# A change to a kernel

A Trainium2 kernel in raw Bass. Each change is traced through the code before it is run; then its result is given, and at the end why.

## The inputs

From the reference program:

~~~python
kernel_name = 'mk_seq_preln_d1_jaxref_r4_e9ffb5'
~~~

The reference program's inputs, by name, type and shape:

~~~text
L0_attn_x: float32 [2, 2048, 256]
L0_attn_Wq: float32 [256, 256]
L0_attn_bq: float32 [256]
L0_attn_Wk: float32 [256, 256]
L0_attn_bk: float32 [256]
L0_attn_Wv: float32 [256, 256]
L0_attn_bv: float32 [256]
L0_attn_Wo: float32 [256, 256]
L0_attn_bo: float32 [256]
L0_attn_decay_params: float32 [16, 2]
L0_attn_mix_weights: float32 [16, 2]
L0_ffn_W1: float32 [1024, 256]
L0_ffn_b1: float32 [1024]
L0_ffn_W2: float32 [256, 1024]
L0_ffn_b2: float32 [256]
~~~

## The kernel

This version passes the check below. Parts that the changes do not touch are left out, as marked.

~~~python
from contextlib import ExitStack
import concourse.bass as bass
from concourse import mybir
F32 = mybir.dt.float32
F16 = mybir.dt.float16
ALU = mybir.AluOpType
ACT = mybir.ActivationFunctionType
AX = mybir.AxisListType
P = 128
BATCH, SEQ, EMBED = 2, 2048, 256
HEADS, HEAD_DIM, DECAYS = 16, 16, 2
FF = 4 * EMBED
EC = EMBED // P
FC = FF // P
BLOCKS = SEQ // P
PAIRS = HEADS // 2
STEPS = BATCH * PAIRS
# ... lines 18 to 21 left out
LEVELS = (1024, 512, 256, 128)
RAW = len(LEVELS)
ROWS = DECAYS * HEAD_DIM
STACK = 3 * ROWS
MAXROWS = 2
SCALE = 32.0
W_SCALE = 64.0
MAXUNIT = 1024.0
LN_EPS = 1e-5
Q_EPS = 1e-5
QUADS = 16
# ... lines 33 to 55 left out
class PairBuilder:
    CHUNKS = 2 * (RAW + 1)
# ... lines 58 to 67 left out
    def load(self, sp, pair):
        half = P // 2
        q_rows = self.scr["q"].rearrange("n b m (h r) t -> (b m h) r n t", r=ROWS)[pair]
        sp.dma_start(self.qk[0:half], q_rows).then_inc(self.qk_in, QUADS)
# ... lines 72 to 111 left out
    def multiply(self, c):
        level, side = self.at(c)
        self.nc.gpsimd.tensor_tensor(self.source(c), self.half_view(self.qk[:], level, side),
                                     self.factors(level, side), ALU.mult).then_inc(self.decayed_ready, 1)
    def cast(self, act, c, builds):
        level, side = self.at(c)
        if level < RAW:
            act.wait_ge(self.decayed_ready, (self.CHUNKS - 2) * builds + c - 1)
        self.nc.scalar.copy(self.half_view(self.hi[:, level], level, side), self.source(c)).then_inc(self.hi_ready, 1)
    def rest(self, eng, ops, c, builds):
        level, side = self.at(c)
        eng.wait_ge(self.hi_ready, self.CHUNKS * builds + c + 1)
        ops.tensor_tensor(self.half_view(self.lo[:, level], level, side), self.source(c),
                                     self.half_view(self.hi[:, level], level, side), ALU.subtract).then_inc(self.lo_ready, 1)
def token_block(nc, a, keep, builder, scr):
    ident, wot = keep["ident"], keep["wot"]
    with ExitStack() as ctx:
        def sb(name, shape, dt=F32):
            return ctx.enter_context(nc.sbuf_tensor(name, shape, dt))
        def sem(name):
            return ctx.enter_context(nc.semaphore(name))
# ... lines 133 to 225 left out
        def _(pool):
# ... lines 227 to 237 left out
            nc.gpsimd.tensor_copy(keep["ident16"][:], ident[:])
# ... lines 239 to 277 left out
            pool.wait_ge(builder.qk_in, builder.loaded(0))
            for c in range(2, builder.CHUNKS):
                if c >= 4:
                    pool.wait_ge(builder.lo_ready, c - 1)
                builder.multiply(c)
        @block.vector
        def _(dve):
# ... lines 285 to 289 left out
            def x_hat_of(g, u):
                taken = [0]
                def step(ins):
                    taken[0] += 1
                    ins.then_inc(dve_step, 1)
                    dve.wait_ge(dve_step, DVE_STEPS * g + taken[0])
# ... lines 296 to 298 left out
            def x_t_of(g, u):
                dve.wait_ge(xt_act, g + 2)
                dve.wait_ge(qk_done, 4 * g + 4)
                nc.vector.tensor_tensor(xt_lo[:, u], turn[:], xt_hi[:, u], ALU.subtract).then_inc(xt_dve, 1)
# ... lines 303 to 309 left out
            nc.vector.tensor_tensor(mix_w[:], mix_w[:], mix_m[:].broadcast_to([P, 2, DECAYS]),
                                    ALU.subtract).then_inc(mix_diff, 1)
            nc.vector.tensor_scalar(mix_h[:], mix_h[:], mix_hm[:, 0:1], None, ALU.subtract).then_inc(mix_diff, 1)
# ... lines 313 to 318 left out
            nc.vector.tensor_scalar(mix_h[:], mix_h[:], mix_hm[:, 0:1], None, ALU.mult).then_inc(mix_ready, 1)
            first(nc.vector.tensor_tensor(mix_w[:], mix_w[:], mix_m[:].broadcast_to([P, 2, DECAYS]), ALU.mult))
            nc.vector.tensor_scalar(kbias[:], k_bias_in[:], SCALE, None, ALU.mult)
            nc.vector.tensor_scalar(bv_all[:], bv_all[:], W_SCALE, None, ALU.mult)
            first(nc.vector.tensor_scalar(qscale[:], mix_w[:], SCALE, None, ALU.mult))
            first(nc.vector.tensor_tensor(qbias[:], qscale[:], q_bias_in[:].unsqueeze(2).broadcast_to([P, 2, DECAYS]),
                                          ALU.mult))
            first(nc.vector.tensor_scalar(qscale[:], qscale[:], 1.0 / W_SCALE, None, ALU.mult))
            x_t_of(0, 0)
            for k, m in enumerate((2, 1, 0)):
                dve.wait_ge(w_taken, k + 1)
                nc.vector.scalar_tensor_tensor(out=w_lo[:, m].rearrange("p c f -> p (c f)"), in0=qk_bank[:, m],
                                               scalar=W_SCALE, in1=w_hi[:, m].rearrange("p c f -> p (c f)"),
                                               op0=ALU.mult, op1=ALU.subtract).then_inc(w_lo_ready, 1)
            x_hat_of(1, 1)
            dve.wait_ge(ones_done, 2)
            def body(g, u, more, rests=()):
                dve.wait_ge(stored[u], STORES * QUADS * (g // 2 + 1))
                for h in range(2):
                    dve.wait_ge(v_done, 2 * g + h + 1)
                    nc.vector.tensor_tensor(
                        v_out[:, u, :, 2 * h:2 * h + 2, 0:HEAD_DIM].rearrange("p h t d -> p t h d"),
                        v_bank[:, h].rearrange("p (t h d) -> p t h d", t=2, d=HEAD_DIM),
                        bv_all[:].rearrange("p (h d) -> p h d", d=HEAD_DIM).unsqueeze(1)
                        .broadcast_to([P, 2, HEADS, HEAD_DIM]), ALU.add).then_inc(v_taken, 1)
# ... lines 344 to 347 left out
                for m in range(2):
                    dve.wait_ge(qk_done, 4 * g + m + 9)
                    nc.vector.tensor_scalar(k_out[:, u, m], qk_bank[:, m], SCALE / W_SCALE, kbias[:, m:m + 1],
                                            ALU.mult, ALU.add).then_inc(k_taken, 1)
                for c in rests:
                    builder.rest(dve, nc.vector, c, 0)
# ... lines 354 to 361 left out
        def _(act):
            act.dma_start(decay_h[:], a["decay"]).then_inc(small_in, QUADS)
            act.dma_start(mix_h[:], a["mix"]).then_inc(small_in, QUADS)
            for m in range(2):
                src = bass.AP(a["mix"].tensor, m * 8 * DECAYS, [[DECAYS, 8], [0, HEAD_DIM], [1, DECAYS]])
                act.dma_start(mix_w[:, m, :], src).then_inc(small_in, QUADS)
# ... lines 368 to 371 left out
            for name, tile in (("bo", keep["bo_all"]), ("b2", keep["b2_all"])):
                act.dma_start(tile[:], bass.AP(a[name].tensor, 0, [[0, P], [1, EMBED]])).then_inc(later_in, QUADS)
            act.dma_start(keep["b1_col"][:], a["b1"].rearrange("(c p) -> p c", p=P),
# ... lines 375 to 378 left out
            def x_t_of(g, u):
                act.wait_ge(turned, g + 2)
                act.wait_ge(qk_done, 4 * g + 4)
                nc.scalar.copy(xt_hi[:, u], turn[:]).then_inc(xt_act, 1)
# ... lines 383 to 389 left out
            for k, m in enumerate((2, 1, 0, 3)):
                act.wait_ge(w_turned, k + 1)
                if m == 3:
                    nc.scalar.copy(wot[:].rearrange("p c f -> p (c f)"), qk_bank[:, m]).then_inc(w_taken, 1)
# ... lines 394 to 397 left out
            def body(g, u, more, casts=()):
# ... lines 399 to 402 left out
                for c in casts:
                    if c == 0:
                        act.wait_ge(builder.qk_in, builder.loaded(0))
                    builder.cast(act, c, 0)
# ... lines 407 to 420 left out
            for c in (8, 9):
                builder.cast(act, c, 0)
            act.wait_ge(later_in, 3 * QUADS)
        @block.tensor
        def _(pe):
            def turn_x(g, u):
# ... lines 427 to 429 left out
                for c in range(EC):
                    for t in range(TILES):
                        last = nc.tensor.transpose(turn[:, c, t * P:(t + 1) * P], x[:, u, t, c * P:(c + 1) * P], ident[:])
                last.then_inc(turned, 1)
            def turn_w(m):
                for ec in range(EC):
                    for fc in range(EC):
                        src = wo_turned if m == 3 else wn[:, m]
                        last = nc.tensor.transpose(qk_bank[:, m, (ec * EC + fc) * P:(ec * EC + fc + 1) * P],
                                                   src[:, fc, ec * P:(ec + 1) * P], ident[:])
# ... lines 440 to 451 left out
            def body(g, u, more):
# ... lines 453 to 457 left out
                for t in range(TILES):
                    for j, (c, x_part, w_part) in enumerate(parts):
                        last = nc.tensor.matmul(v_bank[:, t // 2, (t % 2) * EMBED:(t % 2 + 1) * EMBED],
                                                x_part[:, u, c, t * P:(t + 1) * P], w_part[:, 2, c],
                                                start=(j == 0), stop=(j == len(parts) - 1), skip_group_check=True)
# ... lines 463 to 475 left out
            for_groups(pe, body)
SLOTS = BLOCKS * 2
UNIT_SLOTS = BLOCKS // 2
UNITS = 4
# ... lines 480 to 491 stand in the diff
def ring_item(slot, k):
    turns = sum(1 for s in range(min(slot, 0), max(slot, 0)) if s % UNIT_SLOTS == TURN_SLOT and s >= 1 - UNIT_SLOTS)
# ... lines 494 to 499 stand in the diff
    for level, hs in enumerate(LEVELS):
        mate = (at // hs) ^ 1
        for col in range(mate * hs, (mate + 1) * hs, min(hs, 512)):
            parts.append((level, col, min(hs, 512)))
    parts.append((RAW, at, P))
    return [p for p in parts if side is None or p[1] // HALF == side]
def attention_block(nc, a, keep, builder, scr):
    ident = keep["ident"]
    with ExitStack() as ctx:
        def sb(name, shape, dt=F32):
            return ctx.enter_context(nc.sbuf_tensor(name, shape, dt))
        def sem(name):
            return ctx.enter_context(nc.semaphore(name))
        q_stack = [sb(f"q_stack{h}", [STACK + MAXROWS, 2, RAW + 1, HALF], F16) for h in range(2)]
        k_stack = [sb(f"k_stack{h}", [STACK + MAXROWS, RAW + 1, SEQ], F16) for h in range(2)]
        probs = sb("probs", [P, 4, HALF])
        diag = [sb(f"diag{h}", [P, BLOCKS, P]) for h in range(2)]
        mask = [sb(f"mask{h}", [P, P]) for h in range(2)]
# ... lines 518 to 526 stand in the diff
        abs_sum = sb("abs_sum", [P, 2])
        cut = sb("cut", [P, 2])
        neg_cut = sb("neg_cut", [P, 2])
        heads_out = sb("heads_out", [P, 2, 512])
        tile = [ctx.enter_context(nc.psum_tensor(f"tile{t}", [P, 2, 512], F32)) for t in range(2)]
        ring = ctx.enter_context(nc.psum_tensor("ring", [P, RING, 512], F32))
        acc = ctx.enter_context(nc.psum_tensor("acc", [P, 512], F32))
        tile_full = sem("tile_full")
        exp_done = sem("exp_done")
        probs_used = sem("probs_used")
        ring_full = sem("ring_full")
        ring_free = sem("ring_free")
# ... lines 539 to 547 stand in the diff
        k_in = [[sem(f"k_in{h}_{x}") for x in range(2)] for h in range(2)]
        q_in = [[[sem(f"q_in{h}_{half}_{x}") for x in range(2)] for half in range(2)] for h in range(2)]
        mask_in = [sem(f"mask_in{h}") for h in range(2)]
        v_in = [sem(f"v_in{h}") for h in range(2)]
        qk_in, lo_ready = builder.qk_in, builder.lo_ready
# ... lines 553 to 557 left out
        LO_ROWS = RAW * UNIT_SLOTS
        CHUNKS = builder.CHUNKS
        PART_DMAS = 3
        w_rows = builder.w_rows()
        ternary, below = builder.ternary(), builder.below()
# ... lines 563 to 574 stand in the diff
                row = (2 * k + h) * ROWS
                hi, lo = builder.hi, builder.lo
                for j, part in enumerate((hi, lo, hi) if k else (hi, hi, lo)):
                    src = part[row:row + ROWS, level:level + count, first:first + columns]
                    if k:
                        dst = k_stack[h][j * ROWS:(j + 1) * ROWS, level:level + count, first:first + columns]
                    elif columns == HALF:
                        dst = q_stack[h][j * ROWS:(j + 1) * ROWS, first // HALF, level:level + count, :]
                    else:
                        dst = q_stack[h][j * ROWS:(j + 1) * ROWS, :, level]
                    sp.dma_start(dst, src).then_inc(done, QUADS)
            def load_raw(h, builds):
                sp.wait_ge(lo_ready, CHUNKS * (builds - 1) + 2)
                for k in range(2):
                    load_part(h, k, raw_in[h], RAW, 1, 0, SEQ)
            def load_q(h, half, x):
                load_part(h, 0, q_in[h][half][x], 2 * x, 2, half * HALF, HALF)
            def load_k(h, x):
                load_part(h, 1, k_in[h][x], 2 * x, 2, 0, SEQ)
            def load_v(h, pair):
                sp.dma_start(v_ones[h][:], scr["v"].rearrange("b (h s) p k c -> (b h) s p k c", s=2)[pair, h]
                             ).then_inc(v_in[h], QUADS)
# ... lines 597 to 604 stand in the diff
                sp.wait_ge(acc_free, UNITS * i + u + 2)
                h, half = u // 2, u % 2
                row = (i // PAIRS) * HEADS + i * 2 + (half * HEADS + h)
                sp.dma_start(scr["out"].rearrange("b f h r t -> (b f h) r t")[row], heads_out[:, u % 2]
# ... lines 609 to 615 left out
            for x in range(2):
                load_q(0, 1, x)
            load_v(0, 0)
            load_raw(1, 1)
# ... lines 620 to 626 stand in the diff
                    load_k(1, x)
                    load_q(1, 1, x)
                sp.wait_ge(acc_free, UNITS * i + 1)
# ... lines 630 to 636 stand in the diff
                        sp.dma_start(w_rows[m].rearrange("p (c e) -> p c e", c=chunks),
                                     a[name].rearrange("(c p) e -> p c e", p=P)).then_inc(ffn_w_in, QUADS)
                if more:
                    sp.wait_ge(blocks_seen, SLOTS * i + BLOCKS + 1)
                    load_mask(0, i + 1)
                    load_raw(0, i + 2)
                store_out(i, 0)
# ... lines 644 to 650 stand in the diff
                    sp.wait_ge(lo_ready, CHUNKS * (i + 2))
                    load_q(0, 0, 1)
                    load_k(0, 1)
                    for x in range(2):
                        load_q(0, 1, x)
# ... lines 656 to 662 stand in the diff
                    sp.wait_ge(blocks_seen, SLOTS * i + 2 * BLOCKS + 1)
                    load_mask(1, i + 1)
                    load_raw(1, i + 2)
                store_out(i, 2)
# ... lines 667 to 673 stand in the diff
            for h in range(2):
                sp.wait_ge(out_stored[h], (2 * STEPS + 1) * QUADS)
                sp.wait_ge(mask_in[h], QUADS * STEPS)
                sp.wait_ge(raw_in[h], 2 * PART_DMAS * QUADS * STEPS)
                for done in (*q_in[h][0], *q_in[h][1], *k_in[h]):
                    sp.wait_ge(done, PART_DMAS * QUADS * STEPS)
                sp.wait_ge(v_in[h], QUADS * STEPS)
            sp.wait_ge(qk_in, builder.loaded(STEPS - 1))
            sp.wait_ge(rows_in, QUADS * UNITS * STEPS)
        @block.gpsimd
        def _(pool):
            def free(c, builds):
                if c == 2:
                    pool.wait_ge(qk_in, builder.loaded(builds))
                pool.wait_ge(lo_ready, CHUNKS * builds + max(c - 1, 2))
            def diag_minus_max(h, half, count):
                pool.wait_ge(max_ready, count)
# ... lines 691 to 698 stand in the diff
                        if kind == "product":
                            free(c, i + 1)
                            builder.multiply(c)
# ... lines 702 to 707 stand in the diff
            def cast(c, builds):
                if c == 0:
                    act.wait_ge(qk_in, builder.loaded(builds))
                    for h in range(2):
                        act.wait_ge(raw_in[h], 2 * PART_DMAS * QUADS * builds)
                level, side = builder.at(c)
                if side == 0 and level in (0, 2):
                    for h in range(2):
                        for done in (q_in[h][0][level // 2], q_in[h][1][level // 2], k_in[h][level // 2]):
                            act.wait_ge(done, PART_DMAS * QUADS * builds)
                builder.cast(act, c, builds)
            act.sem_inc(acc_free, 1)
            for h in range(2):
                act.sem_inc(out_stored[h], QUADS)
            act.wait_ge(unit_ready, 1)
            for h in range(2):
# ... lines 724 to 755 stand in the diff
        @block.vector
        def _(dve):
            def ring_bank(n):
                return ring[:, n % RING]
            def max_block(slot, b, i, o=0):
                h, q = b // BLOCKS % 2, b % BLOCKS
                out = part_max[:, b // UNIT_SLOTS % 2, b % UNIT_SLOTS]
                for k in range(ITEMS):
                    n = ring_item(slot, k)
                    if q == 0 and k == ITEMS - 1:
                        dve.wait_ge(mask_in[h], QUADS * (i + 1 + b // SLOTS))
                    dve.wait_ge(ring_full, RING_STEP * o + n + AHEAD_ITEMS + 1)
                    if k < ITEMS - 1:
                        nc.vector.tensor_reduce(out[:, k:k + 1], ring_bank(n), AX.X, ALU.max).then_inc(ring_free, 1)
                        continue
                    nc.vector.tensor_reduce(out[:, 3:4], ring_bank(n)[:, 0:3 * P], AX.X,
                                            ALU.max).then_inc(blocks_seen, 1)
# ... lines 773 to 795 stand in the diff
                                        apply_absolute_value=True).then_inc(sums_ready, 1)
            def make_ternary():
                dve.wait_ge(total_ready, 1)
                nc.vector.tensor_scalar(cut[:], ring[:, 0, 0:2], 1.0 / (FF * EMBED), Q_EPS, ALU.mult, ALU.add
                                        ).then_inc(cuts_ready, 1)
                dve.wait_ge(cuts_ready, 1)
                nc.vector.tensor_scalar(neg_cut[:], cut[:], -0.5, None, ALU.mult)
                nc.vector.tensor_scalar(cut[:], cut[:], 0.5, None, ALU.mult).then_inc(cuts_ready, 1)
                dve.wait_ge(cuts_ready, 2)
                for m in range(2):
# ... lines 806 to 810 left out
                    nc.vector.scalar_tensor_tensor(out=ternary[m], in0=w_rows[m], scalar=cut[:, m:m + 1], in1=below,
                                                   op0=ALU.is_gt, op1=ALU.subtract).then_inc(ternary_ready, 1)
            def take_turn(q):
                dve.wait_ge(w_turned, q + 1)
                nc.vector.tensor_copy(w_turns[q], ring[:, (q + 1) % RING]).then_inc(w_taken, 1)
            nc.vector.memset(ones[:], 1.0)
# ... lines 817 to 826 stand in the diff
                        max_block(s, s + LEAD, i, o)
                    u = s // UNIT_SLOTS + 1
# ... lines 829 to 841 stand in the diff
                        sum_weight(1)
                if not more:
                    make_ternary()
                    for q in range(W_TURNS):
# ... lines 846 to 848 left out
        def _(pe):
            def max_scores(slot, b, ks, i, o=0):
                h, q = b // BLOCKS % 2, b % BLOCKS
                q0 = q * P % HALF
                parts = score_parts(q, None)
                banks = [[parts[0]], [parts[1]], [parts[2]], parts[3:]]
                for k in ks:
                    n = ring_item(slot, k)
                    if n + AHEAD_ITEMS - RING + 1 > 0:
                        pe.wait_ge(ring_free, RING_STEP * o + n + AHEAD_ITEMS - RING + 1)
                    need = {(0, 0): (k_in[h][0], q_in[h][0][0]), (0, 3): (k_in[h][1], q_in[h][0][1]),
                            (UNIT_SLOTS, 0): (q_in[h][1][0],), (UNIT_SLOTS, 3): (q_in[h][1][1],)}.get((q, k), ())
                    for done in need:
                        pe.wait_ge(done, PART_DMAS * QUADS * (i + 1 + b // SLOTS))
                    if (q, k) == (0, 3):
                        pe.wait_ge(raw_in[h], 2 * PART_DMAS * QUADS * (i + 1 + b // SLOTS))
                    col = 0
                    for j, (level, first, width) in enumerate(banks[k]):
                        last = nc.tensor.matmul(ring[:, n % RING, col:col + width],
                                                q_stack[h][0:STACK, q // UNIT_SLOTS, level, q0:q0 + P],
                                                k_stack[h][0:STACK, level, first:first + width],
                                                start=(j == 0), stop=True, skip_group_check=True)
                        if k == ITEMS - 1 and j == 0 and slot >= 0 and slot % BLOCKS == BLOCKS - 1:
                            last.then_inc(stack_free[slot // BLOCKS], 1)
                        col += width
                    last.then_inc(ring_full, 1)
            def turn_max(slot, count, more=True, o=0):
# ... lines 876 to 883 stand in the diff
                pe.wait_ge(exp_done, EXPS * o + t + 1)
                started = set()
                for level, first, width in score_parts(kb, half):
                    col = first - half * HALF
                    bank, at = col // 512, col % 512
                    out = tile[t % 2][:, bank, at:at + width]
                    if level == RAW:
                        last = nc.tensor.matmul(out, diag[h][:, kb], ident[:], is_transpose=True,
                                                start=bank not in started, stop=True, skip_group_check=True)
                    else:
                        last = nc.tensor.matmul(out, k_stack[h][:, level, kb * P:(kb + 1) * P],
                                                q_stack[h][:, half, level, col:col + width],
                                                start=bank not in started, stop=True, skip_group_check=True)
                    started.add(bank)
                last.then_inc(tile_full, 1)
            def products(j, o):
                u = j // UNIT_SLOTS
                h = u // 2
                for par in range(2):
                    t = 2 * j + par
                    pe.wait_ge(exp_done, EXPS * o + t + 3)
                    for qt in range(2):
                        row = (2 * par + qt) * ROWS
                        last = nc.tensor.matmul(acc[row:row + ROWS], v_ones[h][:, t % BLOCKS],
                                                probs[:, t % 4, qt * 512:(qt + 1) * 512],
                                                start=(j % UNIT_SLOTS == 0), stop=(j % UNIT_SLOTS == UNIT_SLOTS - 1),
                                                skip_group_check=True)
                        if j % UNIT_SLOTS == UNIT_SLOTS - 1 and (par, qt) == (0, 1):
                            last.then_inc(probs_used, 1)
                last.then_inc(acc_full if j % UNIT_SLOTS == UNIT_SLOTS - 1 else probs_used, 1)
            def total_weights():
                pe.wait_ge(sums_ready, 2)
                nc.tensor.matmul(ring[:, 0, 0:2], ones[:], abs_sum[:], start=True, stop=True).then_inc(total_ready, 1)
            def turn_w(q):
# ... lines 918 to 920 left out
                if q >= RING:
                    pe.wait_ge(w_taken, q - RING + 1)
                for j in range(4):
                    if m == 0:
                        src = rows[:, (q % 2) * 4 + j, (q // 2) * P:(q // 2 + 1) * P]
                    else:
                        f = 2 * (q - 4) + j // 2
                        src = rows[:, j % 2, f * P:(f + 1) * P]
                    last = nc.tensor.matmul(ring[:, (q + 1) % RING, j * P:(j + 1) * P], src, keep["ident16"][:],
                                            start=(j == 0), stop=True, skip_group_check=True)
                last.then_inc(w_turned, 1)
            pe.sem_inc(probs_used, 2)
# ... lines 933 to 971 stand in the diff
    ident, wot = keep["ident"], keep["wot"]
    w1t, w2t = builder.w_turned()
    PART = HEADS * GROUP // P
    with ExitStack() as ctx:
        def sb(name, shape, dt=F32):
            return ctx.enter_context(nc.sbuf_tensor(name, shape, dt))
        def sem(name):
            return ctx.enter_context(nc.semaphore(name))
# ... lines 980 to 990 left out
        z_hi = sb("z_hi", [P, EC, GROUP], F16)
        z_lo = sb("z_lo", [P, EC, GROUP], F16)
        hidden = sb("hidden", [P, FC, GROUP])
        h_hi = sb("h_hi", [P, FC, GROUP], F16)
        h_lo = sb("h_lo", [P, FC, GROUP], F16)
# ... lines 996 to 999 left out
        b2_part = sb("b2_part", [P, 2, EMBED], F16)
        b2_rest = sb("b2_rest", [P, EMBED])
        b2_rows = sb("b2_rows", [P, EMBED], F16)
        pick = sb("pick", [P, P], F16)
# ... lines 1004 to 1030 left out
        def _(sp):
# ... lines 1032 to 1053 left out
            def spread_inverse(g):
# ... lines 1055 to 1059 left out
                for c in range(EC):
                    sp.dma_start(inv_all[:, u, c], rows[c].unsqueeze(0).broadcast_to([HEAD_DIM, HEADS // EC, GROUP])
# ... lines 1062 to 1094 left out
        def _(pool):
            def add_out_bias(g):
# ... lines 1097 to 1099 left out
                nc.gpsimd.tensor_tensor(x_bias[:], x_in[:, g % 2], lead(keep["bo_all"][:], TILES), ALU.add
# ... lines 1101 to 1106 left out
            b2_all = keep["b2_all"]
# ... lines 1108 to 1110 left out
            then(nc.gpsimd.tensor_tensor(b2_rest[:], b2_all[:], b2_part[:, 0], ALU.subtract))
# ... lines 1112 to 1116 left out
            nc.gpsimd.tensor_tensor(b2_rows[64:65], b2_rest[64:65], b2_part[64:65, 1], ALU.subtract).then_inc(b2_ready, 1)
# ... lines 1118 to 1121 left out
        def _(act):
# ... lines 1123 to 1125 left out
            def split_z(g):
                act.wait_ge(turned, g + 1)
                nc.scalar.copy(z_hi[:], turn[:]).then_inc(z_hi_ready, 1)
# ... lines 1129 to 1143 left out
        def _(dve):
# ... lines 1145 to 1152 left out
            def divide(g):
# ... lines 1154 to 1160 left out
                nc.vector.tensor_tensor(heads[:, u], sums[:], inv_all[:, u], ALU.mult).then_inc(heads_ready, 1)
# ... lines 1162 to 1188 left out
            def rest_z(g):
                dve.wait_ge(z_hi_ready, g + 1)
                nc.vector.tensor_tensor(z_lo[:], turn[:], z_hi[:], ALU.subtract).then_inc(z_lo_ready, 1)
            def rest_h(g, f):
                dve.wait_ge(up_taken, FC * g + f + 1)
                nc.vector.tensor_tensor(h_lo[:, f], hidden[:, f], h_hi[:, f], ALU.subtract).then_inc(h_lo_ready, 1)
# ... lines 1195 to 1233 left out
        def _(pe):
# ... lines 1235 to 1263 left out
            def down_bias(g):
# ... lines 1265 to 1268 left out
                for t in range(TILES):
                    nc.tensor.matmul(down[:, t], pick[:], b2_rows[:], start=(t % 2 == 0), stop=False,
                                     skip_group_check=True)
# ... lines 1272 to 1299 left out
def build(nc, a, out):
# ... lines 1301 to 1309 left out
    with ExitStack() as ctx:
        def sb(name, shape, dt=F32):
            return ctx.enter_context(nc.sbuf_tensor(name, shape, dt))
        keep = {"ident": sb("ident", [P, P]), "ident16": sb("ident16", [P, P], F16),
                "wot": sb("wot", [P, EC, EMBED]), "bo_all": sb("bo_all", [P, EMBED]), "b2_all": sb("b2_all", [P, EMBED]),
                "b1_col": sb("b1_col", [P, FC])}
        with ExitStack() as scores:
            builder = PairBuilder(nc, scr, lambda name, shape, dt=F32: scores.enter_context(nc.sbuf_tensor(name, shape, dt)),
                                  lambda name: scores.enter_context(nc.semaphore(name)))
# ... lines 1319 to 1335 left out
~~~

## The check

Each version is built for the chip and then run in the instruction-level simulator with its race detector on. The run must end, and the outputs must be finite and agree with the reference within bounds. A version can fail by a data race, a semaphore race, a deadlock, NaN or inf, wrong values, a read of memory that it has not written, or a refusal by the build. The simulator fills memory that was never written with NaN and refuses most reads of bytes that still belong to an earlier tile.

## Change 1, to the kernel above

~~~diff
--- before.py
+++ after.py
@@ -480,12 +480,12 @@
 LEAD = UNIT_SLOTS + 4
 RING = 3
 ITEMS = 4
-RED_SLOT, TURN_SLOT = 4, 5
+RED_SLOT, TURN_SLOT = 3, 5
 RING_STEP = ITEMS * SLOTS + UNITS
 AHEAD_ITEMS = ITEMS * LEAD + 1
 EXPS = 2 * SLOTS
 W_TURNS = 8
-TOTAL_SLOT, W_SLOT = SLOTS - LEAD + 3, SLOTS - 5
+TOTAL_SLOT, W_SLOT = SLOTS - LEAD + 3, SLOTS - 4
 def for_steps(body):
     for i in range(STEPS):
         body(i, i, i + 1 < STEPS)
@@ -494,6 +494,8 @@
     return ITEMS * slot + k + (turns if slot > 0 else -turns)
 def turn_item(slot, more):
     return ring_item(slot, ITEMS) if more or slot < SLOTS - LEAD else ring_item(SLOTS - LEAD, 0)
+def turn_taken(slot, more, o):
+    return RING_STEP * o + turn_item(slot, more) + AHEAD_ITEMS + 1
 def score_parts(block, side):
     at = block * P
     parts = []
@@ -518,9 +520,9 @@
         v_ones = [sb(f"v_ones{h}", [P, BLOCKS, ROWS]) for h in range(2)]
         part_max = sb("part_max", [P, 2, UNIT_SLOTS, 5])
         row_max = sb("row_max", [P, 2, UNIT_SLOTS])
-        max_repeated = sb("max_repeated", [P, MAXROWS * RAW, UNIT_SLOTS])
+        max_parts = sb("max_parts", [P, MAXROWS, UNIT_SLOTS], F16)
+        max_repeated = sb("max_repeated", [P, MAXROWS, RAW, UNIT_SLOTS], F16)
         max_rows = sb("max_rows", [MAXROWS * RAW * UNIT_SLOTS, P], F16)
-        scrap = sb("scrap", [UNIT_SLOTS, 1])
         unit = sb("unit", [P, 1])
         warm = sb("warm", [P, 1])
         ones = sb("ones", [P, P])
@@ -539,9 +541,9 @@
         acc_full, acc_free = sem("acc_full"), sem("acc_free")
         out_stored = [sem(f"out_stored{h}") for h in range(2)]
         blocks_seen = sem("blocks_seen")
-        max_ready, max_seen = sem("max_ready"), sem("max_seen")
+        max_ready, high_ready, parts_ready = sem("max_ready"), sem("high_ready"), sem("parts_ready")
         repeated_ready = sem("repeated_ready")
-        rows_ready, rows_in = sem("rows_ready"), sem("rows_in")
+        rows_in = sem("rows_in")
         diag_ready = sem("diag_ready")
         stack_free = [sem(f"stack_free{h}") for h in range(2)]
         raw_in = [sem(f"raw_in{h}") for h in range(2)]
@@ -563,12 +565,13 @@
         w_turns = builder.w_turns()
         block = ctx.enter_context(nc.Block())
         masks = bass.AP(scr["hat"].tensor, P - 1, [[4 * P * P, PAIRS], [2 * P * P, 2], [2 * P - 1, P], [1, P]])
-        order = [("rest", 0), ("rest", 1), ("product", 2)]
-        for c in range(3, CHUNKS):
+        order = [("rest", 2)]
+        for c in range(4, CHUNKS):
             order += [("product", c), ("rest", c - 1)]
         order.append(("rest", CHUNKS - 1))
-        pool_steps = (order[:5], order[5:14], order[14:], [])
-        hi_slot = (0, 1, 3, 4, 6, 7, 9, 10, 13, 15)
+        pool_steps = (order[:3], order[3:11], order[11:], [])
+        cast_slot = {2 * c - 3: c for c in range(2, CHUNKS)}
+        raw_slot = {SLOTS - 7: 0, SLOTS - 5: 1}
         @block.sync
         def _(sp):
             def load_part(h, k, done, level, count, first, columns):
@@ -597,8 +600,8 @@
             def load_mask(h, pair):
                 sp.dma_start(mask[h][:], masks[pair % PAIRS, h]
                              ).then_inc(mask_in[h], QUADS)
-            def store_max_rows(h, half, count):
-                sp.wait_ge(rows_ready, count)
+            def store_max_rows(h, half, taken):
+                sp.wait_ge(ring_free, taken)
                 sp.dma_start(q_stack[h][STACK:STACK + MAXROWS, half, 0:RAW],
                              max_rows[:]).then_inc(rows_in, QUADS)
             def store_out(i, u):
@@ -620,7 +623,7 @@
             for x in range(2):
                 load_q(1, 0, x)
             builder.load(sp, 1)
-            store_max_rows(0, 0, 1)
+            store_max_rows(0, 0, turn_taken(TURN_SLOT - UNIT_SLOTS, True, 0))
             def step(i, o, more):
                 sp.wait_ge(stack_free[1], i + 1)
                 for x in range(2):
@@ -630,7 +633,7 @@
                 load_v(1, i)
                 if o > 0:
                     store_out(i - 1, UNITS - 1)
-                store_max_rows(0, 1, UNITS * i + 2)
+                store_max_rows(0, 1, turn_taken(TURN_SLOT, more, o))
                 if o == STEPS - 1:
                     sp.wait_ge(lo_ready, CHUNKS * STEPS)
                     for m, (name, chunks) in enumerate((("W1", FC), ("W2", EC))):
@@ -644,7 +647,7 @@
                 if more:
                     sp.wait_ge(lo_ready, CHUNKS * (i + 1) + 6)
                     load_q(0, 0, 0)
-                store_max_rows(1, 0, UNITS * i + 3)
+                store_max_rows(1, 0, turn_taken(UNIT_SLOTS + TURN_SLOT, more, o))
                 if more:
                     sp.wait_ge(stack_free[0], i + 1)
                     load_k(0, 0)
@@ -656,7 +659,7 @@
                 store_out(i, 1)
                 if more:
                     load_v(0, i + 1)
-                store_max_rows(1, 1, UNITS * i + 4)
+                store_max_rows(1, 1, turn_taken(2 * UNIT_SLOTS + TURN_SLOT, more, o))
                 if i + 2 < STEPS:
                     builder.load(sp, i + 2)
                 if more:
@@ -667,7 +670,7 @@
                 if more:
                     for x in range(2):
                         load_q(1, 0, x)
-                    store_max_rows(0, 0, UNITS * i + 5)
+                    store_max_rows(0, 0, turn_taken(3 * UNIT_SLOTS + TURN_SLOT, more, o))
                 if o == STEPS - 1:
                     store_out(i, UNITS - 1)
             for_steps(step)
@@ -691,8 +694,15 @@
                 part = diag[h][:, half * UNIT_SLOTS:(half + 1) * UNIT_SLOTS]
                 nc.gpsimd.tensor_tensor(part, part, row_max[:, half].unsqueeze(2).broadcast_to([P, UNIT_SLOTS, P]),
                                         ALU.subtract).then_inc(diag_ready, 1)
+            def begin(builds):
+                for c in range(2):
+                    builder.rest(pool, nc.gpsimd, c, builds)
+                for c in range(2, 4):
+                    free(c, builds)
+                    builder.multiply(c)
             pool.sem_inc(diag_ready, 1)
             diag_minus_max(0, 0, 1)
+            begin(1)
             def step(i, o, more):
                 for u in range(1, UNITS + 1 if more else UNITS):
                     for kind, c in (pool_steps[u - 1] if more else ()):
@@ -702,6 +712,8 @@
                         else:
                             builder.rest(pool, nc.gpsimd, c, i + 1)
                     diag_minus_max((u // 2) % 2, u % 2, UNITS * i + u + 1)
+                if i + 2 < STEPS:
+                    begin(i + 2)
             for_steps(step)
         @block.scalar
         def _(act):
@@ -724,32 +736,35 @@
                 rows = k_stack[h][STACK:STACK + MAXROWS, 0:RAW].rearrange("p l x -> p (l x)")
                 nc.scalar.copy(rows, unit[STACK:STACK + MAXROWS].broadcast_to([MAXROWS, RAW * SEQ])
                                ).then_inc(const_ready, 1)
-            def repeat_max(par, count):
-                act.wait_ge(max_ready, count)
-                nc.scalar.copy(max_repeated[:], row_max[:, par].unsqueeze(1).broadcast_to([P, MAXROWS * RAW, UNIT_SLOTS])
+            def repeat_max(count):
+                act.wait_ge(parts_ready, count)
+                nc.scalar.copy(max_repeated[:], max_parts[:].unsqueeze(2).broadcast_to([P, MAXROWS, RAW, UNIT_SLOTS])
                                ).then_inc(repeated_ready, 1)
             nc.scalar.activation(warm[:], ident[:, 0:1], ACT.Exp)
-            repeat_max(0, 1)
+            repeat_max(1)
             act.sem_inc(exp_done, 2)
+            for c in range(2):
+                cast(c, 1)
             def step(i, o, more):
                 def take_unit(u):
                     act.wait_ge(acc_full, UNITS * i + u + 1)
                     act.wait_ge(out_stored[u % 2], QUADS * (2 * i + u // 2 + 1))
                     nc.scalar.copy(heads_out[:, u % 2], acc[:]).then_inc(acc_free, 1)
                 for s in range(SLOTS):
+                    if s % UNIT_SLOTS == 0 and (s > 0 or o > 0):
+                        take_unit(s // UNIT_SLOTS - 1)
                     act.wait_ge(probs_used, SLOTS * o + s + 1)
                     for t in (2 * s, 2 * s + 1):
-                        u = s // UNIT_SLOTS + 1
-                        if s % UNIT_SLOTS == TURN_SLOT and t % 2 and (more or u < UNITS):
-                            repeat_max(u % 2, UNITS * i + u + 1)
                         act.wait_ge(tile_full, EXPS * o + t + 1)
                         nc.scalar.activation(probs[:, t % 4], tile[t % 2][:].rearrange("p a b -> p (a b)"), ACT.Exp,
                                              scale=1.0 / (SCALE * SCALE * HEAD_DIM ** 0.5)).then_inc(exp_done, 1)
-                    if s % UNIT_SLOTS == 0 and (s > 0 or o > 0):
-                        take_unit(s // UNIT_SLOTS - 1)
-                    for c in range(CHUNKS):
-                        if more and hi_slot[c] == s:
-                            cast(c, i + 1)
+                    if more and s in cast_slot:
+                        cast(cast_slot[s], i + 1)
+                    if i + 2 < STEPS and s in raw_slot:
+                        cast(raw_slot[s], i + 2)
+                    u = s // UNIT_SLOTS + 1
+                    if s % UNIT_SLOTS == RED_SLOT and (more or u < UNITS):
+                        repeat_max(UNITS * i + u + 1)
                 if o == STEPS - 1:
                     take_unit(UNITS - 1)
             for_steps(step)
@@ -773,23 +788,26 @@
                     nc.vector.tensor_tensor_reduce(out=diag[h][:, q], in0=ring_bank(n)[:, 3 * P:4 * P], in1=mask[h][:],
                                                    scale=1.0, scalar=-3.0e38, op0=ALU.mult, op1=ALU.max,
                                                    accum_out=out[:, 4:5]).then_inc(ring_free, 1)
-            def finish_max(par, seen, count):
+            def finish_max(par, seen, unit):
                 dve.wait_ge(blocks_seen, seen)
-                if count is not None:
-                    dve.wait_ge(diag_ready, count)
+                if unit >= 1:
+                    dve.wait_ge(diag_ready, unit)
                 nc.vector.tensor_reduce(row_max[:, par], part_max[:, par], AX.X, ALU.max).then_inc(max_ready, 1)
-            def split_max(slot, unit_count, more=True, o=0):
+                dve.wait_ge(max_ready, unit + 1)
+                if unit >= 1:
+                    dve.wait_ge(repeated_ready, unit)
+                nc.vector.tensor_scalar(max_parts[:, 0], row_max[:, par], -1.0 / MAXUNIT, None, ALU.mult
+                                        ).then_inc(high_ready, 1)
+                dve.wait_ge(high_ready, unit + 1)
+                nc.vector.scalar_tensor_tensor(out=max_parts[:, 1], in0=row_max[:, par], scalar=-1.0 / MAXUNIT,
+                                               in1=max_parts[:, 0], op0=ALU.mult,
+                                               op1=ALU.subtract).then_inc(parts_ready, 1)
+            def take_max(slot, unit_count, more=True, o=0):
                 n = turn_item(slot, more)
                 dve.wait_ge(ring_full, RING_STEP * o + n + AHEAD_ITEMS + 1)
                 if unit_count is not None:
                     dve.wait_ge(rows_in, QUADS * unit_count)
-                src = ring_bank(n)[0:MAXROWS * LO_ROWS, 0:P]
-                nc.vector.tensor_scalar(max_rows[:], src, -1.0 / MAXUNIT, None, ALU.mult).then_inc(max_seen, 1)
-                dve.wait_ge(max_seen, (unit_count if unit_count is not None else 0) + 1)
-                nc.vector.scalar_tensor_tensor(out=max_rows[LO_ROWS:], in0=src[LO_ROWS:], scalar=-1.0 / MAXUNIT,
-                                               in1=max_rows[LO_ROWS:], op0=ALU.mult,
-                                               op1=ALU.subtract).then_inc(rows_ready, 1)
-                nc.vector.tensor_copy(scrap[:], src[0:UNIT_SLOTS, 0:1]).then_inc(ring_free, 1)
+                nc.vector.tensor_copy(max_rows[:], ring_bank(n)[0:MAXROWS * LO_ROWS, 0:P]).then_inc(ring_free, 1)
             def sum_weight(m):
                 dve.wait_ge(ffn_w_in, 2 * QUADS)
                 nc.vector.tensor_reduce(abs_sum[:, m:m + 1], w_rows[m], AX.X, ALU.add,
@@ -817,10 +835,10 @@
             nc.vector.memset(unit[:], MAXUNIT).then_inc(unit_ready, 1)
             for s in range(-LEAD, 0):
                 max_block(s, s + LEAD, 0)
-                if s % UNIT_SLOTS == RED_SLOT and s + LEAD >= UNIT_SLOTS:
-                    finish_max(0, s + LEAD + 1, None)
-                if s % UNIT_SLOTS == TURN_SLOT and s + LEAD >= UNIT_SLOTS:
-                    split_max(s, None)
+                if s == RED_SLOT - UNIT_SLOTS:
+                    finish_max(0, s + LEAD + 1, 0)
+                if s == TURN_SLOT - UNIT_SLOTS:
+                    take_max(s, None)
             def step(i, o, more):
                 for s in range(SLOTS):
                     if more or s + LEAD < SLOTS:
@@ -829,13 +847,9 @@
                     if not more and u == UNITS:
                         continue
                     if s % UNIT_SLOTS == RED_SLOT:
-                        seen = SLOTS * i + s + LEAD + 1
-                        if not more and s + LEAD >= SLOTS:
-                            dve.wait_ge(ring_free, RING_STEP * o + ring_item(SLOTS - LEAD - 1, ITEMS - 1) + AHEAD_ITEMS + 1)
-                            seen = SLOTS * STEPS
-                        finish_max(u % 2, seen, UNITS * i + u)
+                        finish_max(u % 2, SLOTS * i + s + LEAD + 1, UNITS * i + u)
                     if s % UNIT_SLOTS == TURN_SLOT:
-                        split_max(s, UNITS * i + u, more, o)
+                        take_max(s, UNITS * i + u, more, o)
                     if not more and s == SLOTS - LEAD:
                         sum_weight(0)
                     if not more and s == SLOTS - LEAD + 1:
@@ -876,8 +890,8 @@
                 n = turn_item(slot, more)
                 pe.wait_ge(ring_free, RING_STEP * o + n + AHEAD_ITEMS - RING + 1)
                 pe.wait_ge(repeated_ready, count)
-                nc.tensor.transpose(ring[0:MAXROWS * LO_ROWS, n % RING, 0:P],
-                                    max_repeated[:].rearrange("p r b -> p (r b)"), ident[:]).then_inc(ring_full, 1)
+                nc.tensor.matmul(ring[0:MAXROWS * LO_ROWS, n % RING, 0:P], max_repeated[:].rearrange("p m r b -> p (m r b)"),
+                                 keep["ident16"][:], start=True, stop=True, skip_group_check=True).then_inc(ring_full, 1)
             def scores(t, o):
                 u, kb = t // BLOCKS, t % BLOCKS
                 h, half = u // 2, u % 2
@@ -933,39 +947,39 @@
             pe.sem_inc(stack_free[1], 1)
             for s in range(-LEAD, 0):
                 max_scores(s, s + LEAD, range(ITEMS), 0)
-                if s % UNIT_SLOTS == TURN_SLOT and s + LEAD >= UNIT_SLOTS:
+                if s == TURN_SLOT - UNIT_SLOTS:
                     turn_max(s, 1)
             pe.wait_ge(const_ready, 2)
             def step(i, o, more):
-                for s in range(SLOTS):
-                    ahead = more or s + LEAD < SLOTS
+                def ahead(s, ks):
+                    if more or s + LEAD < SLOTS:
+                        max_scores(s, s + LEAD, ks, i, o)
+                for s in range(0, SLOTS, 2):
                     if s % UNIT_SLOTS == 0:
                         u = s // UNIT_SLOTS
                         pe.wait_ge(rows_in, QUADS * (UNITS * i + u + 1))
                         pe.wait_ge(diag_ready, UNITS * i + u + 2)
+                    ahead(s, (0,))
                     scores(2 * s, o)
-                    if ahead:
-                        max_scores(s, s + LEAD, (0, 1), i, o)
+                    ahead(s, (1,))
                     scores(2 * s + 1, o)
-                    if s == SLOTS - 1 and o == STEPS - 1:
-                        products(s - 1, o)
-                    if ahead:
-                        max_scores(s, s + LEAD, (2, 3), i, o)
-                    j = s if s == SLOTS - 1 and o == STEPS - 1 else s - 1
-                    if j < 0 and o > 0:
-                        products(SLOTS - 1, o - 1)
-                    if j >= 0:
-                        if j % UNIT_SLOTS == 0:
-                            pe.wait_ge(acc_free, UNITS * i + j // UNIT_SLOTS + 1)
-                        if j % (2 * UNIT_SLOTS) == 0:
-                            pe.wait_ge(v_in[j // (2 * UNIT_SLOTS)], QUADS * (i + 1))
-                        products(j, o)
-                    if s % UNIT_SLOTS == TURN_SLOT and (more or s + UNIT_SLOTS < SLOTS):
-                        turn_max(s, UNITS * i + s // UNIT_SLOTS + 2, more, o)
-                    if not more and s == TOTAL_SLOT:
+                    ahead(s, (2, 3))
+                    scores(2 * s + 2, o)
+                    ahead(s + 1, (0, 1))
+                    scores(2 * s + 3, o)
+                    ahead(s + 1, (2, 3))
+                    if s % UNIT_SLOTS == 0:
+                        pe.wait_ge(acc_free, UNITS * i + s // UNIT_SLOTS + 1)
+                    if s % (2 * UNIT_SLOTS) == 0:
+                        pe.wait_ge(v_in[s // (2 * UNIT_SLOTS)], QUADS * (i + 1))
+                    products(s, o)
+                    products(s + 1, o)
+                    if s % UNIT_SLOTS == TURN_SLOT - 1 and (more or s + UNIT_SLOTS < SLOTS):
+                        turn_max(s + 1, UNITS * i + s // UNIT_SLOTS + 2, more, o)
+                    if not more and s == TOTAL_SLOT - 1:
                         total_weights()
-                    if not more and s >= W_SLOT and s < W_SLOT + W_TURNS // 2:
-                        for q in range(2):
+                    if not more and s >= W_SLOT:
+                        for q in range(W_TURNS // 2):
                             turn_w(2 * (s - W_SLOT) + q)
             for_steps(step)
 def ffn_block(nc, a, keep, builder, scr, out):
~~~

### Trace

1. Hunks in order.
- Constants: RED_SLOT 4→3, W_SLOT becomes SLOTS-4; new helper `turn_taken`.
- Buffers: `max_parts` [128,2,8] F16 added, `max_repeated` becomes F16 [128,2,4,8], `scrap` dropped.
- Semaphores: `max_seen` and `rows_ready` go, `high_ready` and `parts_ready` come.
- Pool order: `order`, `pool_steps`, `begin`; Scalar's cast slots: `cast_slot`, `raw_slot`.
- Sync: `store_max_rows` waits on `ring_free` instead of `rows_ready`.
- Scalar: `repeat_max` reads `max_parts`; raw casts move one step earlier; `take_unit` moves to the slot start.
- Vector: `finish_max` splits the maxima itself, `take_max` replaces `split_max`, and the last-step `ring_free` wait before `finish_max` is removed.
- Tensor: `turn_max` is a matmul with `ident16`; the step loop goes by pairs of slots.

2. Sizes: BLOCKS 16, UNIT_SLOTS 8, SLOTS 32, LEAD 12, ITEMS 4, RING 3, CHUNKS 10, LO_ROWS 32.
- `turn_max` writes `ring[0:64, bank, 0:128]`: the stationary operand is 128×64 F16, the moving one 128×128 F16, the output fp32 in one bank. Legal.
- `max_rows` is [64,128], matching the copy in `take_max`.

3. Does the item numbering still hold? Slot 5 has items 20..23 and its turn is item 24; `ring_item(6, 0)` is 25. On PE the turn is issued in iteration s=4, after `ahead(s + 1, (2, 3))`, so item 24 follows 23. In the prologue the turn comes at s=-3 on both engines. In the last step `turn_item(21, False)` is `ring_item(20, 0)` = 82, right after 81, the last item of slot 19. Consistent.

4. Does `store_max_rows` see its rows? `ring_free` is raised by DVE alone, once per item. `turn_taken` is the item's index plus one, and that item's increment rides on `tensor_copy(max_rows[:], ...)`. The next rewrite waits `rows_in`. Closed on that instruction's own increment.

5. Could the pair loop on PE hang?
- First trip: `scores(0)` to `scores(3)` wait `exp_done` 1..4; two are given at the start, and exps 0 and 1 supply the rest.
- Exp slot s+1 needs `probs_used` s+2, that is, products 0..s-1, all of earlier trips.
- At s=8, ACT's `take_unit(0)` waits `acc_full` from `products(7)`, issued in trip s=6; `products(8)` waits `acc_free` 2, which `take_unit(0)` gives.
- Trip 30 issues products 30 and 31. No cycle appears.
- `turn_w` at s=28 takes q 0..3, and at s=30 takes 4..7.

6. Could Pool and ACT lock each other?
- `begin(1)`: `rest(0)` needs `hi_ready` 11, given by ACT's `cast(0, 1)` after `repeat_max(1)`. Two rests bring `lo_ready` to 12, which both `free(2, 1)` and `free(3, 1)` ask.
- Steps: `rest 2` needs cast 2 at slot 1; `product 4` needs `lo_ready` 13; `rest 3` needs cast 3 at slot 3; then diag for u=1, due at PE slot 8.
- The middle group ends at `rest 7`, needing cast 7 at slot 11, before diag u=2 due at 16. The last ends at `rest 9`, cast 9 at slot 15, before slot 24.
- Raw casts at slots 25 and 27 feed `begin(i + 2)`. The raw loads for that build wait `blocks_seen` 32i+33, reached at slot 20. Nothing printed closes a cycle.

7. `finish_max` with RED_SLOT 3, first trip, at s=-5: block s+LEAD = 7, `seen` = 8. The block's last item issues two instructions:
- `nc.vector.tensor_reduce(out[:, 3:4], ...).then_inc(blocks_seen, 1)`
- `nc.vector.tensor_tensor_reduce(out=diag[h][:, q], ..., accum_out=out[:, 4:5]).then_inc(ring_free, 1)`

The eighth `blocks_seen` comes from the first of them. The second writes `part_max[:, 0, 7, 4]` afterwards and raises only `ring_free`. Then `finish_max` runs `dve.wait_ge(blocks_seen, seen)`, skips the `diag_ready` wait because unit is 0, and reduces `part_max[:, par]` over all five columns of blocks 0..7. That includes column 4 of block 7.

8. Is there another wait between that write and the read? With unit 0, none: `max_block(-5, 7, 0)` ends with the accumulating instruction and the reduce is the next engine instruction. For s=3: block 15, `seen` = 16, extra wait `diag_ready` ≥ 1, already met by Pool's opening `sem_inc` and unrelated to this write. At s=19 in the last step: block 31, the same. The next wait on `ring_full` comes only in a later `max_block`.

9. Does Vector queue order cover it? The Trainium skill says, on the VectorE page, that the drain between Vector instructions does not make a same-engine read-after-write safe, and that a small value just written may be read stale without a semaphore. Here the written thing is a [P,1] accumulator output, and the reader comes directly after. So issue order does not close it.

10. How did the earlier form avoid it? With RED_SLOT 4, `seen` included block 8 (or 16), whose first reduce starts after block 7's accumulator instruction and whose increment thus stands behind it. In the last step at s=20, no further block exists, and the removed line `dve.wait_ge(ring_free, ... ring_item(SLOTS - LEAD - 1, ITEMS - 1) + AHEAD_ITEMS + 1)` waited on exactly the accumulator instruction of the last block. Both coverings are gone: the reduce moved one slot earlier, and the explicit wait was dropped. Neither `max_ready` nor `high_ready` replaces it, since both come after the read.

11. Remaining places, briefly.
- `max_parts[:, 0]` is rewritten after `repeated_ready` ≥ unit, so ACT's earlier read is done; its read by the second split waits `high_ready`.
- `row_max` is read after `max_ready`; its rewrite waits `diag_ready`, which covers Pool's read.
- `max_repeated` is rewritten after `parts_ready`, behind a `take_max` that waited for the PE read by `ring_full`.
- In the last step `sum_weight` and `make_ternary` stay as they were.

12. Weighing: the only open fault is the unguarded read of column 4 of the unit's last block in `part_max`, met already in the prologue at s=-5 (`part_max[:, 0, 7, 4]`) and again in every unit. It holds on every schedule, as no semaphore stands between writer and reader. The forecast is that the race detector reports a Vector write against a Vector read of `part_max`, before any wrong number could be compared.

Verdict before the run: it fails with a data race (chance of passing: 10 in 100).

### Result

The version failed with a data race.

~~~text
RaceCondition: Single-core race (core 0)
READ(part_max) without proper synchronization with prior op WRITE(part_max) which is DVE instruction #238, but this READ is only synchronized with DVE instructions through #237.
Prior Instruction I-6601 : DVE TENSOR_TENSOR_REDUCE_MULT_MAX out=[dt.float32@diag0_set+896:[[2048, 128], [1, 128]], dt.float32@part_max_set+39:[[80, 128], [1, 1]]] in=[dt.float32@ring_set+384:[[1536, 128], [1, 128]], dt.float32@mask0_set:[[128, 128], [1, 128]], -300000000000000000000000000000000000000, 1] isa_opcode=174 verify=True op_name=TENSOR_TENSOR_REDUCE_MULT_MAX rd1_en=True subdim=0 shape=CustomDveShape.TTSS imm2=0.0 row=1 perf_max=0 stateful=False 
Current Instruction I-6603 : DVE TensorReduce wait:S[blocks_seen]>=8 out=[dt.float32@row_max_set:[[16, 128], [1, 8]]] in=[dt.float32@part_max_set:[[80, 128], [5, 8], [1, 5]]] op=AluOpType.max axis=AxisListType.X  update:S[max_ready]++1
~~~

## Trying a fix

Step 7 found this fault: DVE #238, I-6601, writes `part_max` at offset 39, column 4 of block 7. I-6603 reads it, but its `blocks_seen` wait for 8 reaches only #237. Waiting for that block's final `ring_free` increment inside `finish_max` covers every call.

~~~diff
--- before.py
+++ after.py
@@ -789,6 +789,6 @@
                                                    scale=1.0, scalar=-3.0e38, op0=ALU.mult, op1=ALU.max,
                                                    accum_out=out[:, 4:5]).then_inc(ring_free, 1)
-            def finish_max(par, seen, unit):
-                dve.wait_ge(blocks_seen, seen)
+            def finish_max(par, slot, unit, o=0):
+                dve.wait_ge(ring_free, RING_STEP * o + ring_item(slot, ITEMS - 1) + AHEAD_ITEMS + 1)
                 if unit >= 1:
                     dve.wait_ge(diag_ready, unit)
@@ -837,5 +837,5 @@
                 max_block(s, s + LEAD, 0)
                 if s == RED_SLOT - UNIT_SLOTS:
-                    finish_max(0, s + LEAD + 1, 0)
+                    finish_max(0, s, 0)
                 if s == TURN_SLOT - UNIT_SLOTS:
                     take_max(s, None)
@@ -848,5 +848,5 @@
                         continue
                     if s % UNIT_SLOTS == RED_SLOT:
-                        finish_max(u % 2, SLOTS * i + s + LEAD + 1, UNITS * i + u)
+                        finish_max(u % 2, s, UNITS * i + u, o)
                     if s % UNIT_SLOTS == TURN_SLOT:
                         take_max(s, UNITS * i + u, more, o)
~~~

At s=-5 the count is -18 + 49 + 1 = 32, the last increment of eight blocks of four items. At s=19 the item is 81, already issued, so the wait cannot ask for a later block. Each count rides on the accumulator instruction itself, and earlier Vector writes stand before it. No memory is added. The main risk is a second fault in the regrouped Tensor, Scalar or Pool order that the first race hid. Chance of passing: 84 in 100.

The patched version passed the check.

The run confirms that the wait on the accumulator's own `ring_free` increment removes the reported race, and that no second fault showed in the simulator; the patched version was not run on a chip. The patch cures the fault. It gives up no part of the change: `finish_max` stays at `RED_SLOT` 3 and only its wait is exchanged. The change's other hunks passed together, so none is proven alone.

## Why change 1 failed

Vector issue order and its drain do not make a same-engine read-after-write safe. The rule comes from the run's message and the Trainium skill's VectorE page. That page measured stale reads of just-written data on trn2, so a chip may be exposed too; this exact pair was not run there.

Before the change, `RED_SLOT` 4 put one more block's `blocks_seen` increment behind the accumulator, and in the last step the deleted `ring_free` wait covered block 31.

The trace in hindsight. Step 7 decided it, finding the increment on the wrong one of two instructions; steps 8 to 10 closed queue order and showed what had protected the old form.

Step 6 is false in one place: "The raw loads for that build wait `blocks_seen` 32i+33" holds only for `load_raw(1, i + 2)`. `load_raw(0, i + 2)` follows the wait `SLOTS * i + BLOCKS + 1`, that is 32i+17. The conclusion there is unaffected. The last sentence of step 8 is false for the last step: no `max_block` follows s=19 there, and the next `ring_full` wait is that of `take_max` at s=21. It too comes after the read, so the finding stands.

The patched version passed with the pair loop, Pool order, `turn_max` and `store_max_rows` untouched, so in the simulator the doubts weighed in steps 3 to 6 and 11 are settled.

To carry over. When an instruction reads what earlier instructions of its own engine wrote, check that a wait before it, directly or through another engine that waited, counts an increment on the last instruction writing the read bytes, accumulator output included, or on a later compute instruction of the same queue, or that an explicit drain stands between them. An increment on an earlier instruction of that queue does not cover the write.
